# A change to a kernel

A Trainium2 kernel in raw Bass. Each change is traced through the code before it is run; then its result is given, and at the end why.

## The inputs

The reference program's inputs, by name, type and shape:

~~~text
x: float32 [8, 128, 512]
itok_B_2_6: int32 [8]
L0_cond_W_gate: float32 [1376, 512]
L0_cond_W_up: float32 [1376, 512]
L0_cond_W_down: float32 [512, 1376]
L0_cond_A_gate: float32 [1, 16, 16, 512]
L0_cond_B_gate: float32 [1, 16, 1376, 16]
L0_cond_A_up: float32 [1, 16, 16, 512]
L0_cond_B_up: float32 [1, 16, 1376, 16]
L0_cond_A_down: float32 [1, 16, 16, 1376]
L0_cond_B_down: float32 [1, 16, 512, 16]
L0_ffn_weight_q: int32 [512, 512]
L0_ffn_scale: float32 [512, 4]
L0_ffn_zero_point: float32 [512, 4]
L0_ffn_bias: float32 [512]
~~~

## The kernel

This version passes the check below. Parts that the changes do not touch are left out, as marked.

~~~python
from contextlib import ExitStack
import concourse.bass as bass
from concourse import mybir
F32 = mybir.dt.float32
F32R = mybir.dt.float32r
I32 = mybir.dt.int32
ALU = mybir.AluOpType
ACT = mybir.ActivationFunctionType
P = 128
Q = 32
NB, T, H, F, R = 8, 128, 512, 1376, 16
NT = NB * T
HALF = NT // 2
KT = H // P
FB = F // Q
FT = -(-FB // 4)
FQ = FT * Q
F3 = 3 * FQ
LAST = F - F3
NL = LAST // Q
KL = 3 * Q
PAIRS = NB // 2
PT = 2 * T
LORA_SCALE = 0.5
WARM_UPS = 8
PROLOGUE_TILES = 3
def adaln_ffn(nc, x, idx, w_gate, w_up, w_down, a_gate, b_gate, a_up, b_up, a_down, b_down,
# ... lines 28 to 34 left out
    with ExitStack() as ctx:
        size = 212736
        arena = ctx.enter_context(nc.sbuf_tensor("arena", [P, size // 4], F32))
# ... lines 38 to 41 left out
        def room(name, nbytes):
            places[name] = base + top[0]
            top[0] += nbytes
            assert top[0] <= size, (name, top[0])
        def at(name, place, shape, dt=F32, plus=0):
            return nc.alloc_sbuf_tensor_at(name, shape, dt, offset=places[place] + plus)
        room("tokens", 2 * KT * NT * 4)
        room("act", 2 * FT * NT * 4)
        room("wring", 2 * 2 * 2 * KT * P * 4)
        room("wx", 2 * 2 * KT * P * 4)
        room("wy", 2 * KT * P * 4)
        room("temps", 4 * HALF * 4)
        room("by", 2 * FQ * 4 * 4)
        room("bhl", 2 * 2 * P * 4)
        room("sring", 2 * PAIRS * 2 * P * 4)
        room("ady", PAIRS * FQ * 4)
        room("adring", 2 * 2 * P * 4)
        room("tstack", 2 * NT * 4)
        room("wd0", 2 * (FT - 1) * P * 4 + PAIRS * 2 * P * 4)
        room("mask", PT * 4)
        room("sz", 2 * 4 * KT * 4)
        xt_hi = at("xt_hi", "tokens", [P, KT, NT], F32R)
        xt_lo = at("xt_lo", "tokens", [P, KT, NT], F32R, KT * NT * 4)
        dt_hi = at("dt_hi", "tokens", [P, KT, NT], F32R)
        dt_lo = at("dt_lo", "tokens", [P, KT, NT], F32R, KT * NT * 4)
        act_hi = at("act_hi", "act", [P, FT, NT], F32R)
        act_lo = at("act_lo", "act", [P, FT, NT], F32R, FT * NT * 4)
        early = 2 * NT * 4
        x_in = at("x_in", "act", [P, NB, H], F32, early)
        a_in = at("a_in", "act", [P, 2, H], F32, early + 16384)
        w_first = at("w_first", "act", [P, 2, H], F32, early + 20480)
        ad_rows = at("ad_rows", "act", [P, F], F32, early + 24576)
        ident = at("ident", "act", [P, P], F32, early + 30208)
        idx_all = at("idx_all", "act", [P, NB], I32, early + 30720)
        row_off = at("row_off", "act", [P, NB], F32, early + 30752)
        own = at("own", "act", [P, NB], F32, early + 30784)
        row_all = at("row_all", "act", [P, NB], F32, early + 30816)
        row_own = at("row_own", "act", [P, NB], F32, early + 30848)
        row_sum = at("row_sum", "act", [P, 1], F32, early + 30912)
        row_id = at("row_id", "act", [P, 1], mybir.dt.uint32, early + 30880)
        low = FT * NT * 4 + early
        b_in = at("b_in", "act", [P, 2, 2, FB * R], F32, low)
        a_hi = at("a_hi", "act", [P, KT, PAIRS, 2, Q], F32R, low + 11264)
        a_lo = at("a_lo", "act", [P, KT, PAIRS, 2, Q], F32R, low + 11264 + 4096)
        ad_in = at("ad_in", "act", [P, PAIRS, FQ], F32, low + 11264 + 8192)
        w_in = at("w_in", "wx", [P, 2, 2, 4, P])
        w_tr = at("w_tr", "wy", [P, 2, KT, P])
        w_hi = at("w_hi", "wring", [P, 2, 2, KT, P], F32R)
        w_lo = at("w_lo", "wring", [P, 2, 2, KT, P], F32R, 2 * 2 * KT * P * 4)
        silu = at("silu", "temps", [P, 2, HALF])
        actf = at("actf", "temps", [P, 2, HALF], F32, 2 * HALF * 4)
        b_tr = at("b_tr", "by", [P, 2, 4 * FQ])
        b_hi = at("b_hi", "bhl", [P, 2, P], F32R)
        b_lo = at("b_lo", "bhl", [P, 2, P], F32R, 2 * P * 4)
        b_stack = at("b_stack", "sring", [P, 2, PAIRS, 2, P], F32R)
        ad_tr = at("ad_tr", "ady", [P, PAIRS, FT, Q])
        ad_parts = at("ad_parts", "adring", [P, 2, 2, 2, 2, Q], F32R)
        ad_tail = at("ad_tail", "sring", [P, 2, 2, 2, Q], F32R, PAIRS * 2 * P * 4)
        t_stack = at("t_stack", "tstack", [P, 2, NT], F32R)
        bd_tr = at("bd_tr", "tstack", [P, PAIRS, KT, P])
        bd_in = at("bd_in", "wd0", [P, PAIRS, 2, 4, KT * R])
        t_val = at("t_val", "wd0", [P, 2, PT], F32, 8192)
        t_hi = at("t_hi", "wd0", [P, 2, PT], F32R, 8192 + 2048)
        t_lo = at("t_lo", "wd0", [P, 2, PT], F32R, 8192 + 4096)
        mask = at("mask_t", "mask", [P, PT])
        wd_in = at("wd_in", "by", [P, 4, FQ])
        wd_tr = at("wd_tr", "by", [P, FT, P], F32, 4 * FQ * 4)
        part = (FT - 1) * P * 4
        wd_hi = [at(f"wd_hi{s}", p, [P, FT - 1, P], F32R) for s, p in enumerate(("wd0", "wring"))]
        wd_lo = [at(f"wd_lo{s}", p, [P, FT - 1, P], F32R, part) for s, p in enumerate(("wd0", "wring"))]
        wl_hi = [at(f"wl_hi{s}", p, [P, PAIRS, P], F32R, 2 * part) for s, p in enumerate(("wd0", "wring"))]
        wl_lo = [at(f"wl_lo{s}", p, [P, PAIRS, P], F32R, 2 * part + PAIRS * P * 4)
                 for s, p in enumerate(("wd0", "wring"))]
        td_a = [at(f"td_a{h}", p, [P, HALF]) for h, p in enumerate(("wy", "temps"))]
# ... lines 116 to 118 left out
        wq_tr = at("wq_tr", "wy", [P, 2, H])
        wq_hi = at("wq_hi", "tstack", [P, KT, H], F32R)
        wq_lo = at("wq_lo", "sring", [P, KT, H], F32R)
        scale_t = at("scale_t", "sz", [P, 16])
        zero_t = at("zero_t", "sz", [P, 16], F32, 64)
        bias_t = at("bias_t", "bhl", [P, H])
        res = at("res", "wx", [P, 4, H])
        def bank(name):
            return ctx.enter_context(nc.psum_tensor(name, [P, HALF], F32))
        gate_ps = [bank(f"gate_ps{h}") for h in range(2)]
        up_ps = [bank(f"up_ps{h}") for h in range(2)]
        td_ps = [bank(f"td_ps{h}") for h in range(2)]
        down_ps = [bank(f"down_ps{h}") for h in range(2)]
        x_ps = [[up_ps[0], up_ps[1], gate_ps[1], td_ps[0]], [up_ps[1], gate_ps[1]] + td_ps]
        w_ps = [td_ps[1], down_ps[0]]
        a_ps = [down_ps[1], down_ps[0]]
        t_ps = down_ps
        y_ps = gate_ps + up_ps
        def sem(name):
            return ctx.enter_context(nc.semaphore(name))
        x_landed = [sem(f"x_landed{c}") for c in range(4)]
        first_landed = [sem(f"first_landed{g}") for g in range(2)]
        w_landed = [sem(f"w_landed{s}") for s in range(2)]
        up_landed = [sem(f"up_landed{s}") for s in range(2)]
        a_landed = [sem(f"a_landed{g}") for g in range(2)]
        b_landed = sem("b_landed")
        b_up_landed = sem("b_up_landed")
        ad_landed, bd_landed = (sem(n + "_landed") for n in ("ad", "bd"))
        idx_landed = sem("idx_landed")
        rows_made = sem("rows_made")
        wd_landed, wq_landed, sz_landed, bias_landed = (sem(n) for n in ("wd_l", "wq_l", "sz_l", "bias_l"))
        res_landed = [sem(f"res_landed{s}") for s in range(4)]
        out_stored = [sem(f"out_stored{s}") for s in range(4)]
        consts = sem("consts")
        ident_made = sem("ident_made")
        mask_made = sem("mask_made")
        x_tred, x_hied, x_loed = sem("x_tred"), sem("x_hied"), sem("x_loed")
        scratch_set = sem("scratch_set")
        first_tred = sem("first_tred")
        stack_hied, stack_loed = sem("stack_hied"), sem("stack_loed")
        ts_hied, ts_loed = sem("ts_hied"), sem("ts_loed")
        a_tred, a_hied, a_loed = sem("a_tred"), sem("a_hied"), sem("a_loed")
        w_tred, w_hied, w_loed = sem("w_tred"), sem("w_hied"), sem("w_loed")
        ad_moved = sem("ad_moved")
        b_tred, b_hied, b_loed = sem("b_tred"), sem("b_hied"), sem("b_loed")
        ad_tred, ad_hied, ad_loed = sem("ad_tred"), sem("ad_hied"), sem("ad_loed")
        bd_tred = sem("bd_tred")
        t_done, t_hied, t_loed = sem("t_done"), sem("t_hied"), sem("t_loed")
        bank_read = sem("bank_read")
        unit_done = sem("unit_done")
        silu_done, act_done, act_hied, act_loed = (sem(n) for n in ("silu_done", "act_done", "act_hied", "act_loed"))
        td_used = sem("td_used")
        td_done, td_copied, td_summed, td_masked, td_hied, td_loed = (
            sem(n) for n in ("td_done", "td_copied", "td_summed", "td_masked", "td_hied", "td_loed"))
        wd_tred, wd_hied, wd_loed = sem("wd_tred"), sem("wd_hied"), sem("wd_loed")
        down_done, down_hied = sem("down_done"), sem("down_hied")
        wq_zeroed, wq_scaled = sem("wq_zeroed"), sem("wq_scaled")
        wq_tred, wq_hied, wq_loed = sem("wq_tred"), sem("wq_hied"), sem("wq_loed")
        biased = sem("biased")
        y_done, y_added = sem("y_done"), sem("y_added")
        block = ctx.enter_context(nc.Block())
        W_LOAD = 4 * 2 * 16
        W_LAST = 4 * 16
        B_LOAD = 2 * 16
        def peeled(j):
            return j, (j + 1) // 2, j % 2
        def in_loop(i, step):
            first = PROLOGUE_TILES + step
            return i * 2 + first, i + (first + 1) // 2, first % 2
        ROUNDS = (FT - 2 - PROLOGUE_TILES) // 2
        def x_bank(xt, h, c):
            return xt[:, 2 * (c % 2):2 * (c % 2) + 2, h * HALF + c // 2 * PT:h * HALF + (c // 2 + 1) * PT]
        def load_x(eng, c):
            eng.dma_start(x_in[:, 2 * c:2 * c + 2, :], x[2 * c:2 * c + 2].rearrange("b t h -> t b h")
                         ).then_inc(x_landed[c], 16)
        def load_first(eng, g):
            eng.dma_start(w_first[0:KL, g, :], gu_w[g][0:F3, :].rearrange("(m j) h -> m j h", j=FT)[:, 0, :]
                         ).then_inc(first_landed[g], 16)
            eng.dma_start(w_first[KL:P, g, :], gu_w[g][F3:F, :].rearrange("(m j) h -> m j h", j=NL)[:, 0, :]
                         ).then_inc(first_landed[g], 16)
        def load_w(eng, landed, g, j, slot, last=False):
            three = gu_w[g][0:F3, :].rearrange("(a r j) (q c) -> q r a j c", a=3, r=Q, q=4)
            four = gu_w[g][F3:F, :].rearrange("(r j) (q c) -> q r j c", r=Q, q=4)
            for q in range(4):
                rows = slice(q * Q, (q + 1) * Q)
                eng.dma_start(w_in[rows, slot, g, 0:3, :], three[q, :, :, j, :]).then_inc(landed[slot], 16)
                if not last:
                    eng.dma_start(w_in[rows, slot, g, 3, :], four[q, :, j, :]).then_inc(landed[slot], 16)
        def load_ids(eng):
            regs = [eng.alloc_register(f"adapter{b}") for b in range(NB)]
            for b in range(0, NB, 4):
                eng.load(regs[b:b + 4], idx_row[0:1, b:b + 4])
            return [eng.snap(reg, min_val=0, max_val=R - 1) for reg in regs]
        def load_b(eng, landed, g, batches, ids):
            for b in batches:
                rows = slice(b // 2 * Q, (b // 2 + 1) * Q)
                src = gu_b[g][0, ids[b]]
                eng.dma_start(b_in[rows, g, b % 2, 0:3 * FT * R].rearrange("p (q c) -> p q c", q=3),
                              src[0:F3, :].rearrange("(q r j) c -> r q (j c)", q=3, r=Q)).then_inc(landed, 16)
                eng.dma_start(b_in[rows, g, b % 2, 3 * FT * R:FB * R],
                              src[F3:F, :].rearrange("(r j) c -> r (j c)", r=Q)).then_inc(landed, 16)
        @block.sync
        def _(sp):
            load_x(sp, 0)
            load_x(sp, 1)
            load_first(sp, 0)
            load_first(sp, 1)
            ids = load_ids(sp)
            load_b(sp, b_landed, 0, range(NB), ids)
            load_b(sp, b_landed, 1, range(NB // 2, NB), ids)
            load_w(sp, w_landed, 0, 1, 1)
            load_w(sp, w_landed, 1, 1, 1)
            load_w(sp, w_landed, 0, 2, 0)
            def period(tile):
                j, use, slot = tile
                sp.wait_ge(w_tred, j * 2)
                load_w(sp, w_landed, 0, j + 2, slot)
            for j in range(1, PROLOGUE_TILES):
                period(peeled(j))
            with sp.Fori(0, ROUNDS - 1) as i:
                for step in range(2):
                    period(in_loop(i, step))
            period(peeled(FT - 4))
            sp.wait_ge(w_tred, 2 * (FT - 3))
            load_w(sp, w_landed, 0, FT - 1, (FT - 1) % 2, last=True)
            sp.wait_ge(b_loed, FT)
            sp.wait_ge(stack_hied, FT)
            def load_wd(t):
                wd_rows = w_down.rearrange("(q r t) f -> t r q f", q=4, r=Q)[t]
                if t:
                    sp.wait_ge(wd_tred, t)
                for q in range(4):
                    n = FQ if q < 3 else LAST
                    sp.dma_start(wd_in[q * Q:(q + 1) * Q, :, 0:n],
                                 wd_rows[:, :, q * FQ:q * FQ + n]).then_inc(wd_landed, 16)
            load_wd(0)
            load_wd(1)
            sp.wait_ge(td_loed, 2)
            for q in range(4):
                sp.dma_start(wq_int[q * Q:(q + 1) * Q, :, :],
                             wq.rearrange("(b r) (q c) -> q r b c", r=Q, q=4)[q]).then_inc(wq_landed, 16)
            sp.wait_ge(stack_loed, FT)
            sp.dma_start(bias_t[:, :], bias.rearrange("(a n) -> a n", a=1).broadcast_to([P, H])).then_inc(bias_landed, 16)
            def load_res(n):
                if n >= 4:
                    sp.wait_ge(out_stored[n % 4], 16 * (n // 4))
                sp.dma_start(res[:, n % 4, :], x_flat[n * P:(n + 1) * P, :]).then_inc(res_landed[n % 4], 16)
            for n in range(4):
                load_res(n)
            load_wd(2)
            load_wd(3)
            for n in range(NB):
                sp.wait_ge(y_added, n + 1)
                sp.dma_start(out_flat[n * P:(n + 1) * P, :], res[:, n % 4, :]).then_inc(out_stored[n % 4], 16)
                if n + 4 < NB:
                    load_res(n + 4)
            for s in range(4):
                sp.wait_ge(out_stored[s], 16 * (NB // 4))
        @block.gpsimd
        def _(pool):
# ... lines 279 to 298 left out
            for table, dst, landed in ((a_gate, a_in[:, 0, :], a_landed[0]), (a_up, a_in[:, 1, :], a_landed[1]),
                                       (a_down, ad_rows[:, :], ad_landed)):
                pool.indirect_dma_start(
                    out=dst, out_offset=None, in_=table.rearrange("l a r n -> (l a r) n"),
                    in_offset=bass.IndirectOffsetOnAxis(ap=row_id[:, 0:1], axis=0)).then_inc(landed, 16)
            load_b(pool, b_up_landed, 1, range(NB // 2), ids)
            load_w(pool, up_landed, 1, 2, 0)
            def period(tile):
                j, use, slot = tile
                pool.wait_ge(w_tred, j * 2)
                load_w(pool, up_landed, 1, j + 2, slot)
            for j in range(1, PROLOGUE_TILES):
                period(peeled(j))
            for b in range(NB):
# ... lines 313 to 318 left out
            pool.wait_ge(w_tred, 2 * (FT - 3))
            load_w(pool, up_landed, 1, FT - 1, (FT - 1) % 2, last=True)
            for q in range(4):
                for src, dst in ((scale, scale_t), (zero_point, zero_t)):
# ... lines 323 to 329 left out
        def _(act):
            def x_part(h):
                for c in range(4):
                    act.wait_ge(x_tred, 4 * h + c + 1)
                    nc.scalar.copy(x_bank(xt_hi, h, c), x_ps[h][c][:, :].rearrange("p (k t) -> p k t", k=2)
                                   ).then_inc(x_hied, 1)
            def w_part(tile, quads=4):
                j, use, slot = tile
                for g in range(2):
                    act.wait_ge(w_tred, j * 2 + (g - 1))
                    nc.scalar.copy(w_hi[:, slot, g, :, 0:quads * Q], w_tr[:, g, :, 0:quads * Q]).then_inc(w_hied, 1)
            def b_part(tile, quads=4):
                j, use, slot = tile
                m = quads * Q
                src = b_tr[:, :, 0:quads * FQ].rearrange("p g (q j r) -> p g q j r", q=quads, j=FT)[:, :, :, j, :]
                def by_quad(ap):
                    return ap.rearrange("p g (q r) -> p g q r", q=quads)
                nc.scalar.copy(by_quad(b_hi[:, :, 0:m]), src).then_inc(b_hied, 1)
                for p in range(PAIRS):
                    for s in range(2):
                        last = nc.scalar.copy(by_quad(b_stack[s * Q:(s + 1) * Q, slot, p, :, 0:m]),
                                              src[p * Q:(p + 1) * Q])
                last.then_inc(stack_hied, 1)
            def t_part(h):
                act.wait_ge(bank_read, h + 1)
                nc.scalar.copy(t_hi[:, h, :], t_val[:, h, :]).then_inc(t_hied, 1)
                for p in range(2):
                    for g in range(2):
                        last = nc.scalar.copy(t_stack[0:Q, g, h * HALF + p * PT:h * HALF + (p + 1) * PT],
                                              t_val[(2 * p + g) * Q:(2 * p + g + 1) * Q, h, :])
                last.then_inc(ts_hied, 1)
            def ad_part(j, slot, rows=P):
                last = nc.scalar.copy(ad_parts[0:rows, slot, :, :, 0, :],
                                      ad_tr[0:rows, :, j, :].rearrange("p (h a) r -> p h a r", h=2))
                last.then_inc(ad_hied, 1)
            def ad_last():
                act.wait_ge(unit_done, 2 * (FT - 1))
                nc.scalar.copy(ad_tail[0:KL, :, :, 0, :],
                               ad_tr[0:KL, :, FT - 1, :].rearrange("p (h a) r -> p h a r", h=2)).then_inc(ad_hied, 1)
            def evacuate(j, halves=(0, 1)):
                for h in halves:
                    act.wait_ge(unit_done, j * 2 + (h + 1))
                    nc.scalar.activation(silu[:, h, :], gate_ps[h][:, :], ACT.Silu).then_inc(silu_done, 1)
                    act.wait_ge(act_done, j * 2 + (h + 1))
                    nc.scalar.copy(act_hi[:, j, h * HALF:(h + 1) * HALF], actf[:, h, :]).then_inc(act_hied, 1)
            def evacuate_last():
                j = FT - 1
                for h in range(2):
                    act.wait_ge(unit_done, 2 * j + h + 1)
                    nc.scalar.activation(silu[0:KL, h, :], gate_ps[h][0:KL, :], ACT.Silu).then_inc(silu_done, 1)
                    act.wait_ge(act_done, 2 * j + h + 1)
                    nc.scalar.copy(act_hi[0:KL, j, h * HALF:(h + 1) * HALF], actf[0:KL, h, :]).then_inc(act_hied, 1)
            act.wait_ge(scratch_set, 1)
            nc.scalar.activation(silu[0:1, 0, P:P + 1], silu[0:1, 0, 0:1], ACT.Silu)
            act.wait_ge(x_landed[0], 16)
            load_x(act, 2)
            load_x(act, 3)
            x_part(0)
            for g in range(2):
                act.wait_ge(first_tred, g + 1)
                nc.scalar.copy(w_hi[:, 0, g, :, :], w_ps[g][:, :].rearrange("p (k m) -> p k m", k=KT)
                               ).then_inc(w_hied, 1)
            x_part(1)
            for g in range(2):
                act.wait_ge(a_tred, g + 1)
                nc.scalar.copy(a_hi[:, :, :, g, :],
                               a_ps[g][:, :].rearrange("p (k a c) -> p k a c", k=KT, a=PAIRS)).then_inc(a_hied, 1)
            t_part(0)
            act.wait_ge(b_tred, 2)
            b_part(peeled(0))
            t_part(1)
            def period(tile, after, quads=4):
                j, use, slot = tile
                if not isinstance(j, int) or j >= 1:
                    act.wait_ge(unit_done, j * 2)
                w_part(after, quads)
                if isinstance(j, int) and j < 2:
                    evacuate(j, (0,))
                    act.wait_ge(b_tred, 2 * j + 4)
                    b_part(after, quads)
                    if j == 1:
                        act.wait_ge(ad_tred, 1)
                        ad_part(0, 0)
                    evacuate(j, (1,))
                    return
                b_part(after, quads)
                if not isinstance(j, int) or j >= 3:
                    act.wait_ge(td_used, j - 2)
                ad_part(j - 1, 1 - slot)
                evacuate(j)
            for j in range(PROLOGUE_TILES):
                period(peeled(j), peeled(j + 1))
            with act.Fori(0, ROUNDS) as i:
                for step in range(2):
                    period(in_loop(i, step), in_loop(i, step + 1))
            period(peeled(FT - 2), peeled(FT - 1), 3)
            def wd_part(t):
                act.wait_ge(wd_tred, t + 1)
                s = t % 2
                nc.scalar.copy(wl_hi[s][3 * Q:P, :, :], bd_tr[3 * Q:P, :, t, :])
                nc.scalar.copy(wl_hi[s][0:KL, :, :],
                               wd_tr[0:KL, FT - 1:FT, :].broadcast_to([KL, PAIRS, P]))
                nc.scalar.copy(wd_hi[s][:, :, :], wd_tr[:, 0:FT - 1, :]).then_inc(wd_hied, 1)
            act.wait_ge(td_used, FT - 3)
            ad_part(FT - 2, (FT - 2) % 2)
            ad_last()
            wd_part(0)
            evacuate_last()
            for h in range(2):
                act.wait_ge(td_done, h + 1)
                for p in range(2):
                    cols = slice(p * PT, (p + 1) * PT)
                    nc.scalar.copy(td_a[h][3 * Q:P, cols], td_ps[h][2 * p * Q:(2 * p + 1) * Q, cols])
                    last = nc.scalar.copy(td_b[h][3 * Q:P, cols], td_ps[h][(2 * p + 1) * Q:(2 * p + 2) * Q, cols])
                last.then_inc(td_copied, 1)
                act.wait_ge(td_masked, h + 1)
                nc.scalar.copy(act_hi[3 * Q:P, FT - 1, h * HALF:(h + 1) * HALF], td_a[h][3 * Q:P, :]).then_inc(td_hied, 1)
            def down_part(t):
                for h in range(2):
                    act.wait_ge(down_done, 2 * t + h + 1)
                    nc.scalar.copy(dt_hi[:, t, h * HALF:(h + 1) * HALF], down_ps[h][:, :]).then_inc(down_hied, 1)
            for t in range(KT - 1):
                wd_part(t + 1)
                down_part(t)
            for t in range(KT):
                act.wait_ge(wq_tred, t + 1)
                nc.scalar.copy(wq_hi[:, t, :], wq_tr[:, t % 2, :]).then_inc(wq_hied, 1)
            down_part(KT - 1)
        @block.vector
        def _(dve):
            SUB = ALU.subtract
            def x_part(h, banks=range(4)):
                for c in banks:
                    dve.wait_ge(x_hied, 4 * h + c + 1)
                    nc.vector.tensor_tensor(x_bank(xt_lo, h, c), x_ps[h][c][:, :].rearrange("p (k t) -> p k t", k=2),
                                            x_bank(xt_hi, h, c).bitcast(F32), SUB).then_inc(x_loed, 1)
            def w_transpose(tile, quads=4):
                j, use, slot = tile
                w_loads, up_loads = use + slot, use - slot
                if quads == 4:
                    dve.wait_ge(w_landed[slot], w_loads * W_LOAD)
                    if not isinstance(j, int) or j != 1:
                        dve.wait_ge(up_landed[slot], up_loads * W_LOAD)
                else:
                    dve.wait_ge(w_landed[slot], (w_loads - 1) * W_LOAD + W_LAST)
                    dve.wait_ge(up_landed[slot], (up_loads - 1) * W_LOAD + W_LAST)
                for g in range(2):
                    nc.vector.transpose(
                        w_tr[:, g, :, 0:quads * Q].rearrange("p k (a r) -> p a k r", r=Q),
                        w_in[:, slot, g, 0:quads, :].rearrange("p a (r k) -> p a k r", k=KT)).then_inc(w_tred, 1)
            def w_part(tile, quads=4):
                j, use, slot = tile
                for g in range(2):
                    dve.wait_ge(w_hied, j * 2 + (g + 1))
                    m = quads * Q
                    nc.vector.tensor_tensor(w_lo[:, slot, g, :, 0:m], w_tr[:, g, :, 0:m],
                                            w_hi[:, slot, g, :, 0:m].bitcast(F32), SUB).then_inc(w_loed, 1)
            def b_part(tile, quads=4):
                j, use, slot = tile
                dve.wait_ge(b_hied, j + 1)
                m = quads * Q
                src = b_tr[:, :, 0:quads * FQ].rearrange("p g (q j r) -> p g q j r", q=quads, j=FT)[:, :, :, j, :]
                def by_quad(ap):
                    return ap.rearrange("p g (q r) -> p g q r", q=quads)
                nc.vector.tensor_tensor(by_quad(b_lo[:, :, 0:m]), src, by_quad(b_hi[:, :, 0:m]).bitcast(F32),
                                        SUB).then_inc(b_loed, 1)
                dve.wait_ge(b_loed, j + 1)
                for p in range(PAIRS):
                    last = nc.vector.tensor_copy(b_stack[2 * Q:3 * Q, slot, p, :, 0:m],
                                                 b_lo[p * Q:(p + 1) * Q, :, 0:m].bitcast(F32))
                last.then_inc(stack_loed, 1)
            def ad_part(j, slot, rows=P):
                dve.wait_ge(ad_hied, j + 1)
                nc.vector.tensor_tensor(ad_parts[0:rows, slot, :, :, 1, :],
                                        ad_tr[0:rows, :, j, :].rearrange("p (h a) r -> p h a r", h=2),
                                        ad_parts[0:rows, slot, :, :, 0, :].bitcast(F32), SUB).then_inc(ad_loed, 1)
            def evacuate(j, rows=P, halves=(0, 1)):
                for h in halves:
                    dve.wait_ge(silu_done, j * 2 + (h + 1))
                    nc.vector.tensor_tensor(actf[0:rows, h, :], up_ps[h][0:rows, :], silu[0:rows, h, :],
                                            ALU.mult).then_inc(act_done, 1)
                    dve.wait_ge(act_hied, j * 2 + (h + 1))
                    cols = slice(h * HALF, (h + 1) * HALF)
                    nc.vector.tensor_tensor(act_lo[0:rows, j, cols], actf[0:rows, h, :],
                                            act_hi[0:rows, j, cols].bitcast(F32), SUB).then_inc(act_loed, 1)
            def t_mask(h):
                dve.wait_ge(t_done, h + 1)
                for p in range(2):
                    rows = slice(2 * p * Q, 2 * (p + 1) * Q)
                    last = nc.vector.tensor_tensor(t_val[rows, h, :], t_ps[h][rows, p * PT:(p + 1) * PT],
                                                   mask[rows, :], ALU.mult)
                last.then_inc(bank_read, 1)
            def t_part(h):
                dve.wait_ge(bank_read, h + 1)
                for p in range(2):
                    for g in range(2):
                        nc.vector.tensor_copy(t_stack[2 * Q:KL, g, h * HALF + p * PT:h * HALF + (p + 1) * PT],
                                              t_val[(2 * p + g) * Q:(2 * p + g + 1) * Q, h, :])
                dve.wait_ge(t_hied, h + 1)
                nc.vector.tensor_tensor(t_lo[:, h, :], t_val[:, h, :], t_hi[:, h, :].bitcast(F32),
                                        SUB).then_inc(t_loed, 1)
                dve.wait_ge(t_loed, h + 1)
                for p in range(2):
                    for g in range(2):
                        last = nc.vector.tensor_copy(
                            t_stack[Q:2 * Q, g, h * HALF + p * PT:h * HALF + (p + 1) * PT],
                            t_lo[(2 * p + g) * Q:(2 * p + g + 1) * Q, h, :].bitcast(F32))
                last.then_inc(ts_loed, 1)
            def b_transpose(first, step=1):
                for g in range(2):
                    nc.vector.transpose(b_tr[:, g, 0:F].rearrange("p (b r) -> p b r", r=Q)[:, first:FB:step],
                                        b_in[:, g, :, :].rearrange("p e (b c) -> p b e c", c=R)[:, first:FB:step]
                                        ).then_inc(b_tred, 1)
            def ad_move(q):
                n = FQ if q < 3 else LAST
                for p in range(PAIRS):
                    nc.vector.tensor_copy(ad_in[q * Q:(q + 1) * Q, p, 0:n],
                                          ad_rows[p * Q:(p + 1) * Q, q * FQ:q * FQ + n]).then_inc(ad_moved, 1)
            nc.vector.memset(silu[:, 0, 0:P], 0.0).then_inc(scratch_set, 1)
            x_part(0, range(1))
            dve.wait_ge(consts, 8)
            dve.wait_ge(idx_landed, 16)
            nc.vector.scalar_tensor_tensor(out=row_all[:, :], in0=idx_all[:, :], scalar=float(R), in1=row_off[:, :],
                                           op0=ALU.mult, op1=ALU.add).then_inc(rows_made, 1)
            dve.wait_ge(rows_made, 1)
            nc.vector.tensor_tensor(row_own[:, :], row_all[:, :], own[:, :], ALU.mult).then_inc(rows_made, 1)
            dve.wait_ge(rows_made, 2)
            nc.vector.reduce_sum(row_sum[:, 0:1], row_own[:, :], axis=mybir.AxisListType.X).then_inc(rows_made, 1)
            dve.wait_ge(rows_made, 3)
            nc.vector.tensor_copy(row_id[:, 0:1], row_sum[:, 0:1]).then_inc(rows_made, 1)
            x_part(0, range(1, 4))
            for g in range(2):
                dve.wait_ge(w_hied, g + 1)
                nc.vector.tensor_tensor(w_lo[:, 0, g, :, :], w_ps[g][:, :].rearrange("p (k m) -> p k m", k=KT),
                                        w_hi[:, 0, g, :, :].bitcast(F32), SUB).then_inc(w_loed, 1)
            for q in range(1, 4):
                last = nc.vector.tensor_copy(mask[q * Q:(q + 1) * Q, :], mask[0:Q, :])
            last.then_inc(mask_made, 1)
            x_part(1)
            for g in range(2):
                dve.wait_ge(a_hied, g + 1)
                nc.vector.tensor_tensor(a_lo[:, :, :, g, :],
                                        a_ps[g][:, :].rearrange("p (k a c) -> p k a c", k=KT, a=PAIRS),
                                        a_hi[:, :, :, g, :].bitcast(F32), SUB).then_inc(a_loed, 1)
            dve.wait_ge(ad_landed, 16)
            for q in range(3):
                ad_move(q)
            dve.wait_ge(mask_made, 1)
            t_mask(0)
            dve.wait_ge(b_landed, (NB + NB // 2) * B_LOAD)
            dve.wait_ge(b_up_landed, NB // 2 * B_LOAD)
            b_transpose(0, FT)
            t_part(0)
            b_part(peeled(0))
            t_mask(1)
            t_part(1)
            def period(tile, after, quads=4):
                j, use, slot = tile
                w_transpose(after, quads)
                w_part(after, quads)
                if isinstance(j, int) and j == 0:
                    evacuate(j, halves=(0,))
                    b_transpose(1, FT)
                    b_part(after, quads)
                    evacuate(j, halves=(1,))
                    return
                if isinstance(j, int) and j == 1:
                    evacuate(j, halves=(0,))
                    dve.wait_ge(stack_hied, 2)
                    dve.wait_ge(b_loed, 2)
                    b_transpose(2)
                    b_part(after, quads)
                    ad_move(3)
                    dve.wait_ge(ad_moved, 4 * PAIRS)
                    for a in range(PAIRS):
                        nc.vector.transpose(ad_tr[0:KL, a, :, :], ad_in[0:KL, a, :].rearrange("p (r j) -> p j r", j=FT))
                        last = nc.vector.transpose(ad_tr[KL:P, a, 0:NL, :],
                                                   ad_in[KL:P, a, 0:LAST].rearrange("p (r j) -> p j r", j=NL))
                    last.then_inc(ad_tred, 1)
                    ad_part(0, 0)
                    evacuate(j, halves=(1,))
                    return
                b_part(after, quads)
                ad_part(j - 1, 1 - slot)
                evacuate(j)
            for j in range(PROLOGUE_TILES):
                period(peeled(j), peeled(j + 1))
            dve.wait_ge(bd_landed, NB * 16)
            for a in range(PAIRS):
                for t in range(KT):
                    last = nc.vector.transpose(
                        bd_tr[KL:P, a, t, :].rearrange("p (q r) -> p q r", q=4),
                        bd_in[KL:P, a, :, :, t * R:(t + 1) * R].rearrange("p e q c -> p q e c"))
            last.then_inc(bd_tred, 1)
            with dve.Fori(0, ROUNDS) as i:
                for step in range(2):
                    period(in_loop(i, step), in_loop(i, step + 1))
            period(peeled(FT - 2), peeled(FT - 1), 3)
            def wd_transpose(t):
                dve.wait_ge(wd_landed, (t + 1) * 4 * 16)
                if t:
                    dve.wait_ge(wd_loed, t)
                if t == 1:
# ... lines 633 to 635 left out
                for q in range(4):
                    cols = slice(q * Q, (q + 1) * Q)
                    nc.vector.transpose(wd_tr[0:KL, :, cols], wd_in[0:KL, q, :].rearrange("p (r j) -> p j r", j=FT))
                    last = nc.vector.transpose(wd_tr[KL:P, 0:NL, cols],
                                               wd_in[KL:P, q, 0:LAST].rearrange("p (r j) -> p j r", j=NL))
                last.then_inc(wd_tred, 1)
            def wd_part(t):
                s = t % 2
                dve.wait_ge(wd_hied, t + 1)
                nc.vector.tensor_tensor(wl_lo[s][KL:P, :, :], bd_tr[KL:P, :, t, :],
                                        wl_hi[s][KL:P, :, :].bitcast(F32), SUB)
                nc.vector.tensor_tensor(wl_lo[s][0:KL, :, :], wd_tr[0:KL, FT - 1:FT, :].broadcast_to([KL, PAIRS, P]),
                                        wl_hi[s][0:KL, :, :].bitcast(F32), SUB)
                nc.vector.tensor_tensor(wd_lo[s][:, :, :], wd_tr[:, 0:FT - 1, :], wd_hi[s][:, :, :].bitcast(F32),
                                        SUB).then_inc(wd_loed, 1)
            ad_part(FT - 2, (FT - 2) % 2)
            dve.wait_ge(ad_hied, FT)
            nc.vector.tensor_tensor(ad_tail[0:KL, :, :, 1, :],
                                    ad_tr[0:KL, :, FT - 1, :].rearrange("p (h a) r -> p h a r", h=2),
                                    ad_tail[0:KL, :, :, 0, :].bitcast(F32), SUB).then_inc(ad_loed, 1)
            wd_transpose(0)
            wd_part(0)
            evacuate(FT - 1, KL)
            def td_part(h):
                dve.wait_ge(td_copied, h + 1)
                nc.vector.tensor_tensor(td_a[h][KL:P, :], td_a[h][KL:P, :], td_b[h][KL:P, :], ALU.add).then_inc(td_summed, 1)
                dve.wait_ge(td_summed, h + 1)
                for p in range(2):
                    cols = slice(p * PT, (p + 1) * PT)
                    last = nc.vector.tensor_tensor(td_a[h][KL:P, cols], td_a[h][KL:P, cols], mask[KL:P, :], ALU.mult)
                last.then_inc(td_masked, 1)
                dve.wait_ge(td_hied, h + 1)
                cols = slice(h * HALF, (h + 1) * HALF)
                nc.vector.tensor_tensor(act_lo[KL:P, FT - 1, cols], td_a[h][KL:P, :],
                                        act_hi[KL:P, FT - 1, cols].bitcast(F32), SUB).then_inc(td_loed, 1)
            def down_part(t):
                for h in range(2):
                    dve.wait_ge(down_hied, 2 * t + h + 1)
                    cols = slice(h * HALF, (h + 1) * HALF)
                    nc.vector.tensor_tensor(dt_lo[:, t, cols], down_ps[h][:, :], dt_hi[:, t, cols].bitcast(F32),
                                            SUB).then_inc(bank_read, 1)
# ... lines 677 to 705 left out
        def _(pe):
            mm = nc.tensor.matmul
            def project_t(h):
                pe.wait_ge(x_loed, KT * (h + 1))
                pe.wait_ge(a_loed, 2)
                cols = slice(h * HALF, (h + 1) * HALF)
                n = 0
                for w, v in ((a_hi, xt_hi), (a_hi, xt_lo), (a_lo, xt_hi)):
                    for k in range(KT):
                        last = mm(t_ps[h][:, :], w[:, k, 2 * h:2 * h + 2, :, :], v[:, k, cols],
                                  start=n == 0, stop=n == 3 * KT - 1)
                        n += 1
                last.then_inc(t_done, 1)
            products = [(w, v, k) for w, v in ((w_hi, xt_hi), (w_hi, xt_lo), (w_lo, xt_hi)) for k in range(KT)]
            def weights(tile, h, m=P, gates=(0, 1)):
                j, use, slot = tile
                first = isinstance(j, int) and j == 0
                if first:
                    pe.wait_ge(x_hied, KT * (h + 1))
                    if h == 1 or gates[0] == 1:
                        pe.wait_ge(x_loed, KT * (h + 1))
                else:
                    pe.wait_ge(act_done, j * 2 + (h - 1))
                for g in gates:
                    ps = (gate_ps[h], up_ps[h])[g]
                    pe.wait_ge(w_hied, j * 2 + (g + 1))
                    for n, (w, v, k) in enumerate(products[:-1]):
                        if first and n == KT:
                            pe.wait_ge(x_loed, KT * (h + 1))
                        if n == 2 * KT:
# ... lines 736 to 738 left out
            def adapters(tile, h, m=P):
                j, use, slot = tile
                pe.wait_ge(stack_hied, j + 1)
                pe.wait_ge(stack_loed, j + 1)
                pe.wait_ge(ts_hied, h + 1)
# ... lines 744 to 753 left out
            def project_act(j, w, h, rows=P, first=False, last_tile=False):
                pe.wait_ge(act_loed, j * 2 + (h + 1))
                pe.wait_ge(ad_loed, j + 1)
                cols = slice(h * HALF, (h + 1) * HALF)
                w = w[0:rows, h, :, :, :]
                mm(td_ps[h][:, :], w, act_hi[0:rows, j, cols], start=first, stop=False, skip_group_check=True)
                last = mm(td_ps[h][:, :], w, act_lo[0:rows, j, cols], start=False, stop=last_tile,
                          skip_group_check=True)
                if last_tile:
                    last.then_inc(td_done, 1)
                elif h == 1:
                    last.then_inc(td_used, 1)
            def transpose(ps, c, rows):
                return nc.tensor.transpose(ps[:, c * P:(c + 1) * P], rows, ident[:, :])
            def tile_of(ap, k):
                return ap.rearrange("p (m k) -> p k m", k=KT)[:, k]
            def transpose_x(h):
                for c in range(4):
                    if c % 2 == 0:
                        pe.wait_ge(x_landed[2 * h + c // 2], 16)
                    for k in range(2):
                        for b in range(2):
                            last = transpose(x_ps[h][c], 2 * k + b,
                                             tile_of(x_in[:, h * NB // 2 + c // 2 * 2 + b, :], 2 * (c % 2) + k))
                    last.then_inc(x_tred, 1)
# ... lines 779 to 811 left out
            with pe.Fori(0, ROUNDS) as i:
                for step in range(2):
                    tile = in_loop(i, step)
                    for h in range(2):
                        weights(tile, h)
                        adapters(tile, h)
                        project_act(i * 2 + (PROLOGUE_TILES + step - 2), ad_parts[:, tile[2]], h)
            for h in range(2):
                weights(peeled(FT - 2), h)
# ... lines 821 to 862 left out
_INS = ['x', 'itok_B_2_6', 'L0_cond_W_gate', 'L0_cond_W_up', 'L0_cond_W_down', 'L0_cond_A_gate', 'L0_cond_B_gate',
        'L0_cond_A_up', 'L0_cond_B_up', 'L0_cond_A_down', 'L0_cond_B_down', 'L0_ffn_weight_q', 'L0_ffn_scale',
        'L0_ffn_zero_point', 'L0_ffn_bias']
_OUT = ((NB, T, H), 'float32')
def kernel(**inputs):
# ... lines 868 to 873 left out
    for name in _INS:
        a = _np.ascontiguousarray(inputs[name])
        arrays[f"in_{name}"] = a
        args.append(nc.dram_tensor(f"in_{name}", a.shape, _mybir.dt.from_np(a.dtype), kind="ExternalInput").ap())
    out = nc.dram_tensor("out_y", _OUT[0], _mybir.dt.from_np(_np.dtype(_OUT[1])), kind="ExternalOutput").ap()
    adaln_ffn(nc, *args, out)
    r = _run(nc, [arrays], core_ids=[0])
    return r.results[0]["out_y"]
~~~

## The check

Each version is built for the chip and then run in the instruction-level simulator with its race detector on. The run must end, and the outputs must be finite and agree with the reference within bounds. A version can fail by a data race, a semaphore race, a deadlock, NaN or inf, wrong values, a read of memory that it has not written, or a refusal by the build. The simulator fills memory that was never written with NaN and refuses most reads of bytes that still belong to an earlier tile. The race detector takes semaphore waits and drains, with what follows from them, as order. Queue order serves between TensorE's matmuls and transposes, except in the row-tile case below; on another engine it does not order a compute instruction's write after an earlier compute instruction's read, whatever the distance. It also counts as data races, when nothing orders them, two engines on one PSUM bank and 32-partition quadrant, reads included; two matmuls from different row tiles of one tiling mode into one bank and quadrant; and two Pool instructions in which different Q7 cores both read or both write the same 16 partitions, the cores being counted from each operand's start partition. A wait on an engine's compute instruction covers its earlier compute instructions. Most reads of SBUF or PSUM bytes last written under another tensor's name are refused, padding included.

## Change 1, to the kernel above

~~~diff
--- before.py
+++ after.py
@@ -79,7 +79,7 @@
         row_own = at("row_own", "act", [P, NB], F32, early + 30848)
         row_sum = at("row_sum", "act", [P, 1], F32, early + 30912)
         row_id = at("row_id", "act", [P, 1], mybir.dt.uint32, early + 30880)
-        low = FT * NT * 4 + early
+        low = FT * NT * 4 + early + NT * 4
         b_in = at("b_in", "act", [P, 2, 2, FB * R], F32, low)
         a_hi = at("a_hi", "act", [P, KT, PAIRS, 2, Q], F32R, low + 11264)
         a_lo = at("a_lo", "act", [P, KT, PAIRS, 2, Q], F32R, low + 11264 + 4096)
@@ -139,6 +139,7 @@
         x_landed = [sem(f"x_landed{c}") for c in range(4)]
         first_landed = [sem(f"first_landed{g}") for g in range(2)]
         w_landed = [sem(f"w_landed{s}") for s in range(2)]
+        second_landed = [sem("second_landed")] * 2
         up_landed = [sem(f"up_landed{s}") for s in range(2)]
         a_landed = [sem(f"a_landed{g}") for g in range(2)]
         b_landed = sem("b_landed")
@@ -170,6 +171,7 @@
         td_used = sem("td_used")
         td_done, td_copied, td_summed, td_masked, td_hied, td_loed = (
             sem(n) for n in ("td_done", "td_copied", "td_summed", "td_masked", "td_hied", "td_loed"))
+        ad_copied = sem("ad_copied")
         wd_tred, wd_hied, wd_loed = sem("wd_tred"), sem("wd_hied"), sem("wd_loed")
         down_done, down_hied = sem("down_done"), sem("down_hied")
         wq_zeroed, wq_scaled = sem("wq_zeroed"), sem("wq_scaled")
@@ -227,7 +229,7 @@
             load_b(sp, b_landed, 0, range(NB), ids)
             load_b(sp, b_landed, 1, range(NB // 2, NB), ids)
             load_w(sp, w_landed, 0, 1, 1)
-            load_w(sp, w_landed, 1, 1, 1)
+            load_w(sp, second_landed, 1, 1, 1)
             load_w(sp, w_landed, 0, 2, 0)
             def period(tile):
                 j, use, slot = tile
@@ -394,6 +396,13 @@
                 act.wait_ge(a_tred, g + 1)
                 nc.scalar.copy(a_hi[:, :, :, g, :],
                                a_ps[g][:, :].rearrange("p (k a c) -> p k a c", k=KT, a=PAIRS)).then_inc(a_hied, 1)
+            act.wait_ge(ad_landed, 16)
+            for q in range(2, 4):
+                n = FQ if q < 3 else LAST
+                for p in range(PAIRS):
+                    last = nc.scalar.copy(ad_in[q * Q:(q + 1) * Q, p, 0:n],
+                                          ad_rows[p * Q:(p + 1) * Q, q * FQ:q * FQ + n])
+            last.then_inc(ad_copied, 1)
             t_part(0)
             act.wait_ge(b_tred, 2)
             b_part(peeled(0))
@@ -403,18 +412,18 @@
                 if not isinstance(j, int) or j >= 1:
                     act.wait_ge(unit_done, j * 2)
                 w_part(after, quads)
-                if isinstance(j, int) and j < 2:
+                if isinstance(j, int) and j < PROLOGUE_TILES:
                     evacuate(j, (0,))
                     act.wait_ge(b_tred, 2 * j + 4)
                     b_part(after, quads)
-                    if j == 1:
+                    if j == PROLOGUE_TILES - 1:
                         act.wait_ge(ad_tred, 1)
                         ad_part(0, 0)
+                        ad_part(1, 1)
                     evacuate(j, (1,))
                     return
                 b_part(after, quads)
-                if not isinstance(j, int) or j >= 3:
-                    act.wait_ge(td_used, j - 2)
+                act.wait_ge(td_used, j - 2)
                 ad_part(j - 1, 1 - slot)
                 evacuate(j)
             for j in range(PROLOGUE_TILES):
@@ -465,15 +474,14 @@
                                             x_bank(xt_hi, h, c).bitcast(F32), SUB).then_inc(x_loed, 1)
             def w_transpose(tile, quads=4):
                 j, use, slot = tile
-                w_loads, up_loads = use + slot, use - slot
-                if quads == 4:
-                    dve.wait_ge(w_landed[slot], w_loads * W_LOAD)
-                    if not isinstance(j, int) or j != 1:
-                        dve.wait_ge(up_landed[slot], up_loads * W_LOAD)
-                else:
-                    dve.wait_ge(w_landed[slot], (w_loads - 1) * W_LOAD + W_LAST)
-                    dve.wait_ge(up_landed[slot], (up_loads - 1) * W_LOAD + W_LAST)
+                last = W_LOAD if quads == 4 else W_LAST
                 for g in range(2):
+                    if g == 0:
+                        dve.wait_ge(w_landed[slot], (use - 1) * W_LOAD + last)
+                    elif isinstance(j, int) and j == 1:
+                        dve.wait_ge(second_landed[slot], W_LOAD)
+                    else:
+                        dve.wait_ge(up_landed[slot], (use - slot - 1) * W_LOAD + last)
                     nc.vector.transpose(
                         w_tr[:, g, :, 0:quads * Q].rearrange("p k (a r) -> p a k r", r=Q),
                         w_in[:, slot, g, 0:quads, :].rearrange("p a (r k) -> p a k r", k=KT)).then_inc(w_tred, 1)
@@ -572,7 +580,7 @@
                                         a_ps[g][:, :].rearrange("p (k a c) -> p k a c", k=KT, a=PAIRS),
                                         a_hi[:, :, :, g, :].bitcast(F32), SUB).then_inc(a_loed, 1)
             dve.wait_ge(ad_landed, 16)
-            for q in range(3):
+            for q in range(2):
                 ad_move(q)
             dve.wait_ge(mask_made, 1)
             t_mask(0)
@@ -587,26 +595,26 @@
                 j, use, slot = tile
                 w_transpose(after, quads)
                 w_part(after, quads)
-                if isinstance(j, int) and j == 0:
+                if isinstance(j, int) and j < PROLOGUE_TILES:
                     evacuate(j, halves=(0,))
-                    b_transpose(1, FT)
+                    if j < PROLOGUE_TILES - 1:
+                        b_transpose(j + 1, FT)
+                    else:
+                        dve.wait_ge(stack_hied, j + 1)
+                        dve.wait_ge(b_loed, j + 1)
+                        b_transpose(j + 1)
                     b_part(after, quads)
-                    evacuate(j, halves=(1,))
-                    return
-                if isinstance(j, int) and j == 1:
-                    evacuate(j, halves=(0,))
-                    dve.wait_ge(stack_hied, 2)
-                    dve.wait_ge(b_loed, 2)
-                    b_transpose(2)
-                    b_part(after, quads)
-                    ad_move(3)
-                    dve.wait_ge(ad_moved, 4 * PAIRS)
-                    for a in range(PAIRS):
-                        nc.vector.transpose(ad_tr[0:KL, a, :, :], ad_in[0:KL, a, :].rearrange("p (r j) -> p j r", j=FT))
-                        last = nc.vector.transpose(ad_tr[KL:P, a, 0:NL, :],
-                                                   ad_in[KL:P, a, 0:LAST].rearrange("p (r j) -> p j r", j=NL))
-                    last.then_inc(ad_tred, 1)
-                    ad_part(0, 0)
+                    if j == PROLOGUE_TILES - 1:
+                        dve.wait_ge(ad_moved, 2 * PAIRS)
+                        dve.wait_ge(ad_copied, 1)
+                        for a in range(PAIRS):
+                            nc.vector.transpose(ad_tr[0:KL, a, :, :],
+                                                ad_in[0:KL, a, :].rearrange("p (r j) -> p j r", j=FT))
+                            last = nc.vector.transpose(ad_tr[KL:P, a, 0:NL, :],
+                                                       ad_in[KL:P, a, 0:LAST].rearrange("p (r j) -> p j r", j=NL))
+                        last.then_inc(ad_tred, 1)
+                        ad_part(0, 0)
+                        ad_part(1, 1)
                     evacuate(j, halves=(1,))
                     return
                 b_part(after, quads)
~~~

### Trace

1. The hunks in order.
 - `low` grows by `NT * 4` = 4096; `b_in`, `a_hi`, `a_lo`, `ad_in` move.
 - Semaphore `second_landed`, one object listed twice.
 - Semaphore `ad_copied`.
 - SP's up load of tile 1 increments `second_landed`.
 - ACT copies quarters 2 and 3 of `ad_rows` to `ad_in`.
 - ACT `period`: special branch for tiles 0 to 2, both first `ad_part` calls in period 2, the `td_used` wait unconditional.
 - DVE `w_transpose`: one wait before each transpose.
 - DVE moves only quarters 0 and 1.
 - DVE `period`: strided `b_transpose` for tiles 1 and 2, the bulk from block 3, `ad_tr` made in period 2.

2. Layout. FT=11, FB=43, FQ=352, LAST=320, ROUNDS=3. Room "act" is 2*11*1024*4 = 90112 bytes. `low` = 45056+8192+4096 = 57344. `b_in` takes 11008 bytes, to 68352; `a_hi` 68608 to 72704; `a_lo` to 76800; `ad_in` 5632 bytes, to 82432. This fits. The early block ends below 45056, so the moved buffers meet none of it. The arena does not grow.

3. Does an `act_lo` tile land on live `b_in`? Tile j starts at 45056+4096j: tile 2 is 53248 to 57344, tile 3 starts at 57344. Period 2 writes half 0 of tile 2 before the bulk `b_transpose(3)` reads `b_in`, and it stops exactly at the start of `b_in`. The 4096 shift is what makes the later bulk transpose safe.

4. Tile 3 overwrites `b_in` from DVE, which had read it. Queue order does not cover that. ACT in period 2 runs `act.wait_ge(b_tred, 2 * j + 4)`, that is 8, and later increments `act_hied`; DVE waits for `act_hied` 6 at the end of period 2. So the reads are complete before tile 3. Tiles 7 to 9 over `ad_in` are ordered likewise through `ad_tred`, then ACT's later increments. `a_hi` and `a_lo` were read by PE's `project_t`, before `t_done`, which DVE awaited.

5. Weight counts, W_LOAD = 128.
 - Tile 1 is (1,1,1): `w_landed[1]` at 128, one gate load; `second_landed[1]` at 128, eight DMAs of 16.
 - Tile 2 is (2,1,0): both semaphores of slot 0 at 128.
 - Tile 3 (use 2, slot 1): gate 256 from tiles 1 and 3; up (2-1-1)*128+128 = 128 from tile 3 alone.
 - Tile 6 (use 3): 384 on both, from tiles 2, 4, 6.
 - Tile 9 (use 5, slot 1): gate 640, up 512 from tiles 3, 5, 7, 9.
 - Tile 10 (use 5, slot 0): 4*128+64 = 576 on both.
 All are exact totals. SP reloads slot 1 only after `w_tred` 2, and Pool too, hence after both tile 1 waits were met; no later load can fill an earlier count. The same holds at each reuse.

6. Does moving the up wait below the first transpose lose an order on `w_tr`? Its older readers are ACT's `w_hi` copies and DVE's `w_lo` subtractions. The preceding `evacuate` waits for `act_hied`; ACT issued its copies before that increment and had waited for `act_done`, which DVE issues after its subtractions. Both readers are covered without the DMA wait.

7. ACT's copies: `act.wait_ge(ad_landed, 16)` precedes them. Sources are 32 partitions at 0, 32, 64, 96; destinations 32 partitions at 64 and 96. Columns end at 1056 and 1376, and destination widths are 352 and 320. ScalarE may read and write SBUF. The gather behind `ad_landed` needs DVE's `row_id`, made before DVE blocks on anything ACT does later: only `x_hied` 1 is needed, which ACT gives in `x_part(0)`. No cycle.

8. `ad_moved` reaches 2*4 = 8 with two quarters, matching `2 * PAIRS`. `ad_copied` is put on the last of eight ACT copies, and a wait on it covers the earlier ones. The transposes of `ad_in[0:KL]` and `ad_in[KL:P, .., 0:LAST]` thus read only bytes written as `ad_in`. The reads of `ad_rows` finish long before `act_hi` tile 8 at 32768, with `ad_copied` and DVE's later increments between.

9. Blocks of `b_tr`. First calls write {0,11,22,33}, {1,12,23,34}, {2,13,24,35}; the call at j=2 writes 3 to 42, overwriting 11 to 13, 22 to 24 and 33 to 35. Who still reads them? ACT's stack copies for tile 2 end with `stack_hied` 3, and DVE's `b_lo` for tile 2 with `b_loed` 3. Both are awaited as `j + 1` = 3. Tile 3 needs 3, 14, 25, 36, now written; ACT's wait for 8 matches 2+2+2+2. Block 43 is never read, since the last tile takes three quads.

10. `b_lo` and `b_hi` reuse. DVE's next `b_lo` write follows an `evacuate` whose `act_hied` wait implies ACT saw an `act_done` issued after the earlier stack copies, or whose `silu_done` implies PE waited on `stack_loed`. In period 2, `evacuate(2,(0,))` needs unit 5 and so stack 3; in period 3, `act_hied` 6 covers `b_part(3)`. ACT's `b_hi` write follows `act_done` in the same way. Slot 1 of `b_stack` for tile 3 waits on `unit_done` 4, so tile 1's matmuls are finished.

11. `ad_parts`: `ad_part(0, 0)` and `ad_part(1, 1)` fill different slots, and `ad_hied` 1 and 2 match DVE's waits. Period 3 does `ad_part(2, 0)` after `td_used` 1, period 4 `ad_part(3, 1)` after 2, period 9 `ad_part(8, 0)` after 7. The dropped condition was true for every j that still arrives there.

12. Can the later `ad_part(0, 0)` deadlock PE? The loop issues `weights`, `adapters`, then `project_act` for tile j-2, starting with project 1 at tile 3, so project 0 fits tile 2. In that order PE completes unit 5, then waits for `ad_loed` 1. ACT and DVE need unit 5 for half 0, `stack_hied` 3 (from period 1) and `b_tred` 8, but not unit 6. DVE then gives `ad_loed` 1 and 2, and PE goes on to unit 6. `weights(3,0)` needs `act_done` 5, available.
 PE's prologue is left out (779 to 811); an earlier project 0 could stall, but no printed line shows one. Pool's lines 313 to 318 and the omitted parts of `weights`, `adapters` and `wd_transpose` are not judged.

13. Period 2 pairing between ACT and DVE. DVE: `w_part(3)`, half 0, bulk transpose, `b_part(3)`, `ad_tr`, two `ad_part` calls, half 1. ACT: unit 4, `w_part(3)`, half 0, wait 8, `b_part(3)`, `ad_tred`, two `ad_part` calls, half 1. Each handshake occurs in the same order on both sides. No new instruction touches PSUM.

14. The counts, byte ranges and handshakes examined close. The riskiest new access is the bulk `b_transpose(3)` over blocks of earlier tiles and beside `act_lo` tile 2; `dve.wait_ge(stack_hied, j + 1)` and the new `low` close it. The remaining doubt is PE's unprinted prologue. The forecast is that the version passes.

Verdict before the run: it passes the check (chance of passing: 86 in 100).

### Result

The version passed the check.

## Why change 1 passed

A near version failed with a data race:

~~~text
RaceCondition: Single-core race (core 0)
READ(b_in_67) without proper synchronization with prior op WRITE(act_lo_54) which is DVE instruction #93, but this READ is only synchronized with DVE instructions through #92.
Prior Instruction I-1295 : DVE TensorTensor wait:S[act_hied]>=5 out=[dt.float32r@act_lo_54_set+2048:[[11264, 128], [1, 512]]] in=[dt.float32@actf_76_set:[[1024, 128], [1, 512]], dt.float32@act_hi_53_set+2048:[[11264, 128], [1, 512]]] op=AluOpType.subtract  update:S[act_loed]++1
[cut]
~~~

From that version to this one:

~~~diff
--- before.py
+++ after.py
@@ -80,5 +80,5 @@
         row_sum = at("row_sum", "act", [P, 1], F32, early + 30912)
         row_id = at("row_id", "act", [P, 1], mybir.dt.uint32, early + 30880)
-        low = FT * NT * 4 + early
+        low = FT * NT * 4 + early + NT * 4
         b_in = at("b_in", "act", [P, 2, 2, FB * R], F32, low)
         a_hi = at("a_hi", "act", [P, KT, PAIRS, 2, Q], F32R, low + 11264)
~~~

The easiest place to break was `b_in` under `act_lo` tile 2. Period 2 now runs `evacuate(j, halves=(0,))` and only then the bulk `b_transpose(j + 1)`, which reads `b_in` from block 3 on.

`act_lo` starts at 45056 in "act", so tile 2 half 0 takes 53248 to 55296. `low = FT * NT * 4 + early + NT * 4` puts `b_in` at 57344, where tile 3 begins.

Without `+ NT * 4`, `b_in` starts at 53248. The message names that pair: a DVE write at `act_lo` +2048 elements (tile 2, half 0) waiting on `act_hied` 5, then a DVE read of `b_in` ordered only through instruction #92 while the write is #93. The reading instruction is cut from the message; it is likely the bulk transpose, whose first block starts 192 bytes into `b_in`. A wait alone would not help, since the write destroys B data not yet transposed (not run).

The kernel before the change made the bulk transpose in period 1, after which tile 1 ended exactly at 53248. The later tile 3 write is ordered: ACT waits for `b_tred` 8 before the copy behind `act_hied` 6. The rules are the address arithmetic in the code and the message's demand for synchronization on one engine.

On a chip. No chip run of this version is shown, and a pass in the simulator leaves that open.

The trace in hindsight. The forecast was right. Step 3 decided it: it found that the 4096-byte shift keeps `act_lo` tile 2 off `b_in`, which is what the near version's message confirms. Step 4 closed the later overwrite by tile 3.

In step 3, "stops exactly at the start" holds for tile 2 as a whole, which ends at 57344; half 0 alone ends at 55296. The recounts agree: `b_in` to 68352, `ad_in` to 82432, landing counts 256/128, 384/384, 640/512 and 576/576, and `b_tred` 8.

Step 12 rested partly on the unprinted PE prologue, and it left the omitted Pool lines and parts of `weights`, `adapters` and `wd_transpose` open. The pass settles these doubts for the simulator, including the stall over `ad_loed` 1.

To carry over. When a change moves the last read of a staging buffer to a later loop period, compute in bytes which output tiles are written before that read, and check that none of them reaches the buffer in the shared room.
